# A change to a kernel

A Trainium2 kernel in raw Bass. Each change is traced through the code before it is run; then its result is given, and at the end why.

## The inputs

From the reference program:

~~~python
kernel_name = 'mk_decoder_preln_d1_seqx_r8_495d3c'
~~~

The reference program's inputs, by name, type and shape:

~~~text
x: float32 [4, 256, 256]
ctx_512: float32 [4, 256, 64]
L0_attn_Wqkv: float32 [768, 256]
L0_attn_Wout: float32 [256, 256]
L0_xattn_Wq: float32 [64, 64]
L0_xattn_Wk: float32 [64, 64]
L0_xattn_gamma_raw: float32 []
L0_ffn_gate_w: float32 [256, 64]
L0_ffn_bias: float32 [64]
L0_ffn_w_gate: float32 [64, 256, 96]
L0_ffn_w_up: float32 [64, 256, 96]
L0_ffn_w_down: float32 [64, 96, 256]
L0_ffn_ws_gate: float32 [256, 96]
L0_ffn_ws_up: float32 [256, 96]
L0_ffn_ws_down: float32 [96, 256]
~~~

## The kernel

This version passes the check below. Parts that the changes do not touch are left out, as marked.

~~~python
from contextlib import ExitStack
import numpy as np
import concourse.bass as bass
from concourse import mybir
F32 = mybir.dt.float32
BF16 = mybir.dt.bfloat16
I32 = mybir.dt.int32
ALU = mybir.AluOpType
ACT = mybir.ActivationFunctionType
AX = mybir.AxisListType.X
P = 128
B, S, E = 4, 256, 256
T = B * S
NT = T // P
TPB = S // P
H, D = 16, 16
DC = 64
HC = 4
TOPA = max(1, int(S * 0.3))
NE, KE, FF = 64, 6, 96
NG, KG = 8, 4
CAP = 2 * (2 * 128 * KE // NE)
CP = 64
SCALE = 2.5
NP = NE // 2
EPG = 8
PPG = EPG // 2
NSM = NE // EPG
GROUPS = ((0, 2), (2, 4), (4, 6), (6, 8))
NG2 = len(GROUPS)
RA = 8
RP = 22
ROW = 3 * E // 2
SLOTS = NE * CAP
FAR = 16384
NX = 4
BUNDLES = [(0,), (1,)] + [(p, p + 1) for p in range(2, NP - 2, 2)] + [(NP - 2,), (NP - 1,)]
NB = len(BUNDLES)
HOME = [n for n, pairs in enumerate(BUNDLES) for _ in pairs]
# ... lines 40 to 48 stand in the diff
TERMS_K = (0, 1, 2, 0, 1, 0)
KT = len(TERMS_Q) * D
HPC = P // D
STEPS = [(step[:-1] if step[0] not in "FGZ" else step[0], int(step[-1] if step[0] not in "FGZ" else step[1:])) for step in """
    A1a0 X00 A1a1 X10 A1b0 A1c0 A2a0 A1d0 A1b1 A2b0 A2c0 A2d0 A1c1 X20 A2a1 A2b1 F2 A1a2 A2c1 F28 MT0 A2d1 U00 U10 A1d1
    F3 U20 A1b2 F1 A1c2 F11 U30 U40 A1a3 A1d2 U50 A2a2 MS0 MT1 F13 A2b2 U01 A2c2 A1b3 A2d2 F12 U11 A1c3 A2a3 U21 F5 U31
    ME0 F3 U41 A2b3 F2 A2c3 U51 MS1 A2d3 F6 ME1 F3 A1d3 MT2 F8 D1b0 R0 D1a0 U02 D1c0 F3 U12 D1d0 F4 U22 D1e0 F6 D1a1 U32
    D20 F2 U42 F3 U52 ME2 MS2 MT3 F8 U03 F6 D1b1 D1c1 G9 D3a0 D3b0 U13 V0 G18 U23 F4 D1d1 D1e1 U33 D1a2 G1 F3 U43 P0 D21
# ... lines 57 to 71 left out
S_UNITS = [("S", 0, 0), ("S", 0, 1), ("S", 1, 0), ("S", 1, 1), ("S", 1, 2), ("S", 1, 3)]
T_UNITS = [("T", 1, 0), ("T", 0, 0), ("T", 0, 1), ("T", 1, 1), ("T", 0, 2), ("T", 0, 3)]
AREAS = {"gen": [], "proj": [], "unit": [], "out": []}
USES = {"A1b": ("gen", "xnT"), "A1d": ("gen", "v"), "D1a": ("gen", "aT"), "D1d": ("gen", "onT"), "D1e": ("gen", "att"),
        "D3a": ("gen", "x3T"), "D3b": ("gen", "lg"), "X0": ("proj", "QT"), "X1": ("proj", "KT"), "A1c": ("proj", "qk"), "D1b": ("proj", "otok"),
        "P": ("gen", "pos")}
NORMS = []
for _st, _b in STEPS:
# ... lines 80 to 87 left out
    if _st[0] == "U":
        _n = int(_st[1])
        AREAS["unit"] += [(T_UNITS[_n], _b - 1)] * (_b >= 1) + [(S_UNITS[_n], _b)] * (_b < B)
AREAS["unit"] += [("sg", 0), ("sg", 1), ("sd", 0)]
AREAS["gen"] += [("pos", NG2 - 1)]
AREAS["proj"] += [("sd", 1)]
def nth(area, name):
    return AREAS[area].index(name)
def decoder_kernel(nc, x, cosT, sinT, ctxT, wxT, wqkvT, woT, gamma, gate_w, bias, w_gu, w_dn, ws_gu, ws_dn, out):
    slot_dram = nc.dram_tensor("slot_rows", [SLOTS, ROW], F32, kind="Internal").ap()
    z_dram = nc.dram_tensor("expert_rows", [T * 8, E], F32, kind="Internal").ap()
    with ExitStack() as ctx:
        def sb(name, shape, dt=F32):
            return ctx.enter_context(nc.sbuf_tensor(name, shape, dt))
        def pb(name, shape):
            return ctx.enter_context(nc.psum_tensor(name, shape, F32))
        def sem(name):
            return ctx.enter_context(nc.semaphore(name))
        res = sb("res", [P, NT, E])
        rows = sb("rows", [P, NT, ROW])
        x3 = rows[:, :, 0:E]
        meta = rows[:, :, E:ROW].rearrange("p t (e v) -> p t e v", v=2)
        x3T = sb("x3T", [P, 2, T])
        adj = sb("adj", [P, NT, S])
        ring = sb("ring", [P, RA, 2, 2, 2, FF])
        ring_dn = sb("ring_dn", [P, RA, 2, E])
        identf = sb("identf", [P, P])
        identb = sb("identb", [P, P], BF16)
        tri = sb("tri", [P, P], BF16)
        ones = sb("ones", [P, P], BF16)
        gatew = sb("gatew", [P, 2, NE])
# ... lines 119 to 124 stand in the diff
        mv = sb("mv", [P, 3, TPB, 2])
        st6 = sb("st6", [P, TPB, 6])
        rstd = sb("rstd", [P, 3, TPB])
        srs = sb("srs", [P, TPB])
        gam = sb("gam", [P, 4])
        blank = sb("blank", [P, ROW])
        zero = blank[:, 0:E]
        cexp = sb("cexp", [P, 2])
        shift = sb("shift", [P, 3, TPB])
        grow = sb("grow", [P, TPB])
        nmean = sb("nmean", [P, TPB])
        ARENA = 31744
        arena = sb("arena", [P, ARENA])
        at = {"attention": 0, "moe": 0}
        def cut(phase, *shape, dt=F32):
            n = int(np.prod(shape))
            words = n if dt != BF16 else (n + 1) // 2
            a = arena[:, at[phase]:at[phase] + words]
            at[phase] += words
# ... lines 144 to 152 left out
        cosb = cut(AT, S)
        sinb = cut(AT, S)
        xn = cut(AT, 2, TPB, E)
        xnT = cut(AT, 2, 2, S)
        qkc = cut(AT, 4, S)
        qks = cut(AT, 4, S)
        parts = [cut(AT, 3, 4, S, dt=BF16),
                 ring_dn[:, RA - 6:].rearrange("p r e n -> p (r e n)")[:, 0:6 * S].bitcast(BF16).rearrange("p (j a s) -> p j a s", j=3, a=4)]
        qst1, kst1 = cut(AT, H, S, dt=BF16), cut(AT, H, S, dt=BF16)
        simS = cut(AT, NT, S)
        work = cut(AT, 2, S)
# ... lines 164 to 173 left out
        nmT = cut(AT, S, dt=BF16)
        prob = cut(AT, 6, 1024)
        oT = cut(AT, 4, S)
        otok = cut(AT, TPB, E)
        onT = cut(AT, 2, S)
# ... lines 179 to 185 left out
        MO = "moe"
        score = cut(MO, NT, NE)
        sbias = cut(MO, NT, NE)
        hi1, lo1 = cut(MO, NT * NG, 4), cut(MO, NT * NG, 4)
        hi2, lo2, ta2, tb2 = (cut(MO, NT * NG, 2) for _ in range(4))
        hi3, lo3, ta3, tb3 = (cut(MO, NT * NG, 1) for _ in range(4))
        gsum = cut(MO, NT, 12)
        gtop = cut(MO, NT, 8)
        gpick = cut(MO, NT, 8)
        gout = cut(MO, NT, 12)
        gpen = cut(MO, NT, NG)
        cand = cut(MO, NT, NE + 2)
        etop = cut(MO, NT, 8)
        epick = cut(MO, NT, 8)
        eout = cut(MO, NT, NE + 2)
        selb = cut(MO, 2 * NT - 1, NE, dt=BF16)
        wsel = cut(MO, NT, NE)
        wsum = cut(MO, NT)
        kept = cut(MO, NT, NE)
        goal = cut(MO, NT, NE)
        rank = cut(MO, NT, NE)
        top8 = cut(MO, NT, 8)
        place = cut(MO, NT, 8, dt=I32)
        assert at[MO] <= 7680
# ... lines 210 to 215 stand in the diff
        ssh = yrow[:, 0:T // E].rearrange("p a b -> p (a b)")
        rowi = cut(MO, NP, dt=I32)
        wslot = cut(MO, NP)
        xgT = cut(MO, 2, 2, 2, P)
        act = cut(MO, 2, 2, FF)
# ... lines 221 to 227 stand in the diff
        proj = pb("proj", [P, 1024])
        gen = pb("gen", [P, 512])
        outp = pb("outp", [P, 512])
        genb = gen[:, :].bitcast(BF16)
        x_in = [sem(f"x_in{b}") for b in range(B)]
        ctx_in, gamma_in, rope_in, wqkv_in, wo_in, moe_in = (sem(n) for n in ("ctx_in", "gamma_in", "rope_in", "wqkv_in", "wo_in", "moe_in"))
        stack_in = [sem(f"stack_in{b}") for b in range(B)]
        blank_out = sem("blank_out")
        placed = [sem(f"placed{k}") for k in range(KE)]
        z_zeroed = sem("z_zeroed")
        ring_in = [sem(f"ring_in{i}") for i in range(RP)]
        slots_in = [sem(f"slots_in{i}") for i in range(NX)]
        scattered = [sem(f"scattered{i}") for i in range(NY)]
        z_in = [sem(f"z_in{i}") for i in range(NZ)]
        out_done = [sem(f"out_done{i}") for i in range(NZ)]
        dve_step, act_step, pool_step = sem("dve_step"), sem("act_step"), sem("pool_step")
        full = {a: sem(f"{a}_full") for a in AREAS}
        free = {"gen": sem("gen_free"), "proj": sem("proj_free"), "out": sem("out_free"),
                "unit": [sem("unit_free0"), sem("unit_free1")]}
        ident_ready, pads_ready, const_ready, order_ready, pick_ready, moe_pads = (
            sem(n) for n in ("ident_ready", "pads_ready", "const_ready", "order_ready", "pick_ready", "moe_pads"))
        zero_ready, ones_ready = sem("zero_ready"), sem("ones_ready")
        gamma_sig, gamma_ready, vaug_ready = sem("gamma_sig"), sem("gamma_ready"), sem("vaug_ready")
        var_ready, norm_ready, spread_ready = sem("var_ready"), sem("norm_ready"), sem("spread_ready")
        xn_ready, shuffled, sin_done, roped, part0, rest_ready, part1, part2 = (
            sem(n) for n in ("xn_ready", "shuffled", "sin_done", "roped", "part0", "rest_ready", "part1", "part2"))
        shift_ready, sim_ready, adj_row = (sem(n) for n in ("shift_ready", "sim_ready", "adj_row"))
        x3_ready = sem("x3_ready")
        sel_ready, place_ready = sem("sel_ready"), sem("place_ready")
        sh_act = sem("sh_act")
        index_ready = sem("index_ready")
# ... lines 259 to 265 stand in the diff
            n = nth(area, name)
            if area == "unit":
                eng.wait_ge(free["unit"][n % 2], n // 2 + 1)
            else:
                eng.wait_ge(free[area], n + 1)
        def unit_free(name):
            return free["unit"][nth("unit", name) % 2]
        def unit_at(name):
            return unit[:, nth("unit", name) % 2, :]
        def gate_up_weights(p):
            s = p % RP
            if s < RA:
                return ring[:, s].rearrange("p e c g f -> p e c (g f)")
            return ring2[:, s - RA, 0:8 * FF].rearrange("p (e c n) -> p e c n", e=2, c=2)
        def down_weights(p):
            s = p % RP
            return ring_dn[:, s] if s < RA else ring2[:, s - RA, 8 * FF:].rearrange("p (e n) -> p e n", e=2)
        def probs_at(key):
            return prob[:, T_UNITS.index(key), :]
# ... lines 285 to 289 left out
        def _(sp):
            xv = x.rearrange("(t p) e -> p t e", p=P)
            sp.dma_start(ctxs[0:DC, :], ctxT).then_inc(ctx_in, 16)
            sp.dma_start(wx[0:DC, :, 0:DC], wxT.rearrange("a k n -> k a n")).then_inc(ctx_in, 16)
            sp.dma_start(res[:, 0:TPB, :], xv[:, 0:TPB, :]).then_inc(x_in[0], 16)
            sp.dma_start(wqkv, wqkvT.rearrange("(c p) n -> p c n", p=P)).then_inc(wqkv_in, 16)
            sp.dma_start(cosb, cosT).then_inc(rope_in, 16)
            sp.dma_start(sinb, sinT).then_inc(rope_in, 16)
            sp.dma_start(gam[:, 0:1], gamma.to_broadcast((P, 1))).then_inc(gamma_in, 16)
            for b in range(1, B):
                sp.dma_start(res[:, TPB * b:TPB * b + TPB, :], xv[:, TPB * b:TPB * b + TPB, :]).then_inc(x_in[b], 16)
            sp.dma_start(wo, woT.rearrange("(c p) n -> p c n", p=P)).then_inc(wo_in, 16)
            sp.dma_start(gatew[:, :, :], gate_w.rearrange("(c p) n -> p c n", p=P)).then_inc(moe_in, 16)
            sp.dma_start(wsgu[:, :, :], ws_gu.rearrange("(c p) n -> p c n", p=P)).then_inc(moe_in, 16)
            sp.dma_start(wsdn[:, :], ws_dn).then_inc(moe_in, 16)
            sp.dma_start(biasb[:, :], bias.to_broadcast((P, NE))).then_inc(moe_in, 16)
            def ring_fill(p):
                sp.dma_start(gate_up_weights(p).rearrange("p e c n -> p (e c n)"), w_gu[p]).then_inc(ring_in[p % RP], 16)
                sp.dma_start(down_weights(p)[0:FF].rearrange("p e n -> p (e n)"), w_dn[p]).then_inc(ring_in[p % RP], 16)
            def stack(b, j):
                sp.wait_ge((part0, part1, part2)[j], b + 1)
                for a, dst, terms in ((0, qst, TERMS_Q), (1, kst, TERMS_K)):
                    src = parts[b % 2][:, j, 2 * a:2 * a + 2, :].rearrange("p c s -> p (c s)")
                    for n, term in enumerate(terms):
                        if term == j:
                            to = dst[b % 3][n * D:(n + 1) * D].rearrange("p (g c) s -> p g (c s)", c=2)
                            sp.dma_start(to, src).then_inc(stack_in[b], 16)
            later = {("A2d", 1): range(0, 1), ("A2d", 2): range(1, RA - 6), ("D3a", 1): range(RA - 6, RA + 5), ("D3a", 3): range(RA + 5, RP)}
            for stage, b in STEPS:
                if stage == "A2d":
                    if b >= 3:
                        filled(sp, "unit", (T_UNITS[-1], b - 3))
                    for j in range(3):
                        stack(b, j)
                    if b == B - 1:
                        sp.wait_ge(zero_ready, 1)
                        sp.dma_start(slot_dram.rearrange("(a p) w -> p a w", p=P), blank[:, :].unsqueeze(1).broadcast_to((P, SLOTS // P, ROW))).then_inc(blank_out, 16)
                        zv = z_dram.rearrange("(t p k) n -> t p k n", p=P, k=8)
                        for t in range(NT):
                            sp.dma_start(zv[t, :, 0:KE, :], zero[:, :].unsqueeze(1).broadcast_to((P, KE, E))).then_inc(z_zeroed, 16)
                if (stage, b) == ("D3a", 1):
                    filled(sp, "unit", (T_UNITS[-1], 2))
                    sp.wait_ge(adj_row, B)
                if (stage, b) == ("D3a", B - 1):
                    filled(sp, "gen", ("att", B - 1))
                for p in later.get((stage, b), ()):
                    ring_fill(p)
            def slots(g):
                if g >= NX:
                    sp.wait_ge(xt_full, HOME[PPG * (g - NX + 1) - 1] + 1)
                    sp.wait_ge(index_ready, g - NX + 1)
                slot_half(sp, g, 0)
                if g >= NX:
                    slot_half(sp, g, 1)
            for k in range(KE):
                sp.wait_ge(placed[k], 16 * NT)
            for g in range(NX):
                slots(g)
            for p in range(NP):
                if p % PPG == 0 and p // PPG + NX < NSM:
                    slots(p // PPG + NX)
                if p + RP < NP:
# ... lines 352 to 358 stand in the diff
                t, cols = PIECES[i]
                sp.dma_start(zin[:, i % NZ, :, cols], zv[t, :, 0:KE, cols]).then_inc(z_in[i % NZ], 16)
# ... lines 361 to 370 stand in the diff
            for s in range(NZ):
                sp.wait_ge(out_done[s], 16 * len(range(s, len(PIECES), NZ)))
        @block.tensor
        def _(pe):
            mm = nc.tensor.matmul
            def claim(area, name):
                n = nth(area, name)
                if area == "unit":
                    if n >= 2:
                        pe.wait_ge(free["unit"][n % 2], n // 2)
                elif n >= 1:
                    pe.wait_ge(free[area], n)
            def context_projection(m):
                claim("proj", ("QT", 0) if m == 0 else ("KT", 0))
# ... lines 385 to 387 left out
                for n in range(2):
                    last = mm(proj[:, n * 512:(n + 1) * 512], wx[:, m, :], ctxs[:, n * 512:(n + 1) * 512], start=True, stop=True)
                last.then_inc(full["proj"], 1)
            def similarity():
                emptied(pe, "proj", ("KT", 0))
                for u in range(2):
                    for j in range(4):
                        t = 4 * u + j
                        b = t // TPB
                        last = mm(unit[:, u, j * S:(j + 1) * S], cq[:, t * P:(t + 1) * P], ck[:, b * S:(b + 1) * S], start=True, stop=True)
                    last.then_inc(full["unit"], 1)
            def transpose_norm(b):
# ... lines 400 to 402 left out
                for c in range(2):
                    for t in range(TPB):
                        last = nc.tensor.transpose(gen[:, (2 * c + t) * P:(2 * c + t + 1) * P], xn[:, b % 2, t, c * P:(c + 1) * P], identf[:, :])
                last.then_inc(full["gen"], 1)
            def project_qk(b):
                emptied(pe, "gen", ("xnT", b))
# ... lines 409 to 413 left out
                last.then_inc(full["proj"], 1)
# ... lines 415 to 420 left out
            def s_unit(b, key):
# ... lines 422 to 424 left out
                for j in range(1024 // n):
                    h = 1024 // n * u + j
                    area = unit_at((key, b))[:, j * n:(j + 1) * n]
# ... lines 428 to 430 left out
            def t_unit(b, key):
# ... lines 432 to 434 left out
                for j in range(1024 // w):
                    h = 1024 // w * u + j
                    area = unit_at((key, b))[:, j * w:(j + 1) * w]
# ... lines 438 to 489 left out
            def heads_by_token(b):
# ... lines 491 to 495 left out
                last.then_inc(full["proj"], 1)
# ... lines 497 to 534 left out
            def shared_out(n):
                area, to = (("unit", unit_at(("sd", 0))), ("proj", proj))[n]
                claim(area, ("sd", n))
                emptied(pe, "unit", ("sg", n))
                for j in range(4):
                    t = 4 * n + j
                    last = mm(to[:, j * E:(j + 1) * E], hsh[0:FF, t * P:(t + 1) * P], wsdn[:, :], start=True, stop=True)
                last.then_inc(full[area], 1)
# ... lines 543 to 552 left out
            def keep_clock(n, area=proj):
                for _ in range(n):
                    mm(area[:, 0:384], ones[:, :], ones[:, :].unsqueeze(1).broadcast_to((P, 3, P)), start=True, stop=True)
            def tokens_in(n):
                if n >= 2:
                    pe.wait_ge(xt_free, n - 1)
                for j, p in enumerate(BUNDLES[n]):
# ... lines 560 to 562 left out
                    for c in range(2):
                        at = (n % 2) * 512 + j * E + c * P
                        last = nc.tensor.transpose(unit[:, 0, at:at + P], xg[:, g % NX, q, c * P:(c + 1) * P], identf[:, :])
                last.then_inc(xt_full, 1)
            def gate_up(n):
                if n == 0:
                    pe.wait_ge(moe_pads, 1)
                pe.wait_ge(xt_free, n + 1)
                if n >= 2:
                    pe.wait_ge(hid_ready, n - 1)
                for j, p in enumerate(BUNDLES[n]):
                    pe.wait_ge(ring_in[p % RP], 32 * (p // RP + 1))
                    at = (n % 2) * 512 + j * E
                    for c in range(2):
                        for e in range(2):
                            last = mm(unit[CP * e:CP * e + CP, 1, at:at + 2 * FF], xgT[:, n % 2, j, c, CP * e:CP * (e + 1)],
                                      gate_up_weights(p)[:, e, c], start=(c == 0), stop=(c == 1), tile_position=(0, CP * e))
                last.then_inc(gu_full, 1)
            def hidden(n):
                pe.wait_ge(hid_ready, n + 1)
                if n >= 1:
                    pe.wait_ge(ht_free, n)
                for j, _ in enumerate(BUNDLES[n]):
                    last = nc.tensor.transpose(outp[0:FF, j * P:(j + 1) * P], hid[:, n % 2, j, :], identf[:, :])
                last.then_inc(ht_full, 1)
            def down(n):
                pe.wait_ge(ht_free, n + 1)
                if n >= 2:
                    pe.wait_ge(y_free, BUNDLES[n - 2][-1] + 1)
                for j, p in enumerate(BUNDLES[n]):
                    at = (n % 2) * 512 + j * E
                    for e in range(2):
                        last = mm(proj[CP * e:CP * e + CP, at:at + E], hidT[0:FF, n % 2, j, CP * e:CP * (e + 1)],
                                  down_weights(p)[0:FF, e, :], start=True, stop=True, tile_position=(0, CP * e))
# ... lines 597 to 599 left out
                   "D1a": adjacency_turned, "D1b": heads_by_token, "D1d": heads_by_dim, "D1e": project_out,
                   "D3a": transpose_x3, "D3b": router, "P": positions, **{f"U{n}": units(n) for n in range(6)}}
            pe.wait_ge(ones_ready, 1)
            keep_clock(WARM_IN)
            for stage, b in STEPS:
                if stage in run:
                    run[stage](b)
            positions(NG2 - 1)
# ... lines 608 to 617 stand in the diff
                if 0 <= n - 1 < NB:
                    gate_up(n - 1)
                if 0 <= n - 3 < NB:
# ... lines 621 to 641 stand in the diff
            act_fn = nc.scalar.activation
            def link(ins):
                steps[0] += 1
                ins.then_inc(act_step, 1)
                sc.wait_ge(act_step, steps[0])
            def copy_ctx(name, dst):
                filled(sc, "proj", (name, 0))
                nc.scalar.copy(dst, proj[:, :]).then_inc(free["proj"], 1)
            def similarity():
                sc.wait_ge(gamma_in, 16)
                act_fn(gam[:, 1:2], gam[:, 0:1], ACT.Sigmoid).then_inc(gamma_sig, 1)
                for u in range(2):
                    filled(sc, "unit", ("sim", u))
                    nc.scalar.copy(simS[:, 4 * u:4 * u + 4, :].rearrange("p t s -> p (t s)"), unit[:, u, :]).then_inc(sim_ready, 1)
                    act_fn(adj[:, 4 * u:4 * u + 4, :].rearrange("p t s -> p (t s)"), unit[:, u, :], ACT.Sigmoid,
                           scale=1.0 / (HC * (DC // HC) ** 0.5)).then_inc(free["unit"][u], 1)
            def spread(dst, src, kind, b):
                k = int(kind[2]) - 1
                sc.wait_ge(norm_ready, NORMS.index((kind, b)) + 1)
# ... lines 661 to 663 left out
            def rows_of(b):
                return res[:, TPB * b:TPB * b + TPB, :]
            def norm1(b):
                if b >= 2:
                    filled(sc, "gen", ("xnT", b - 2))
                spread(xn[:, b % 2], rows_of(b), "ln1", b).then_inc(xn_ready, 1)
            def mixing(b):
                if b == 0:
                    sc.wait_ge(gamma_ready, 1)
                sc.wait_ge(norm_ready, NORMS.index(("ln2", b)) + 1)
                for t in range(TPB):
                    ins = act_fn(mix[:, t, :], adj[:, TPB * b + t, :], ACT.Identity, bias=shift[:, 1, t:t + 1], scale=gam[:, 3:4])
                ins.then_inc(spread_ready, 1)
            def moe_input(b):
                spread(x3[:, TPB * b:TPB * b + TPB, :], rows_of(b), "ln3", b).then_inc(x3_ready, 1)
            def norm_dims(b):
                filled(sc, "gen", ("xnT", b))
                nc.scalar.copy(xnT[:, b % 2].rearrange("p c s -> p (c s)"), gen[:, :]).then_inc(free["gen"], 1)
            def values(b):
                filled(sc, "gen", ("v", b))
                if b == 0:
                    sc.wait_ge(vaug_ready, 1)
                if b >= 3:
                    filled(sc, "out", (1, b - 3))
                nc.scalar.copy(vaug[:, b % 3, :, :, 0:D], gen[:, :].rearrange("p (t h d) -> p t h d", t=TPB, h=H)).then_inc(free["gen"], 1)
            def first_part(b):
                sc.wait_ge(roped, b + 1)
                if b >= 2:
                    sc.wait_ge(stack_in[b - 2], 16 * 2 * len(TERMS_Q))
                nc.scalar.copy(parts[b % 2][:, 0], qkc).then_inc(part0, 1)
            def second_part(b):
                sc.wait_ge(rest_ready, b + 1)
                nc.scalar.copy(parts[b % 2][:, 1], qkc).then_inc(part1, 1)
            def head_outputs(b, half):
# ... lines 698 to 700 left out
                nc.scalar.copy(oT[:, 2 * half:2 * half + 2, :].rearrange("p g s -> p (g s)"), outp[:, :]).then_inc(free["out"], 1)
# ... lines 702 to 721 left out
            def output_dims(b):
                filled(sc, "gen", ("onT", b))
                nc.scalar.copy(onT.rearrange("p c s -> p (c s)"), gen[:, :]).then_inc(free["gen"], 1)
            def x3_dims(b):
                moe_input(b)
                filled(sc, "gen", ("x3T", b))
                nc.scalar.copy(x3T[:, :, b * S:(b + 1) * S], gen[:, :].rearrange("p (c s) -> p c s", c=2)).then_inc(free["gen"], 1)
            def scores(b):
                if b == 0:
                    filled(sc, "gen", ("v", B - 1))
                filled(sc, "gen", ("lg", b))
                act_fn(score[:, TPB * b:TPB * b + TPB, :], gen[:, 0:TPB * NE].rearrange("p (t e) -> p t e", t=TPB), ACT.Sigmoid).then_inc(free["gen"], 1)
            def shared_silu(n):
                filled(sc, "unit", ("sg", n))
                act_fn(ssh[0:FF, n * 512:(n + 1) * 512], unit_at(("sg", n))[0:FF, 0:512], ACT.Silu).then_inc(sh_act, 1)
# ... lines 737 to 744 left out
            for k in range(KE):
                sc.wait_ge(placed[k], 16 * NT)
            for g in range(NX):
                slot_half(sc, g, 1)
            for m in range(NB + 3):
                if 0 <= m - 1 < NB:
                    n = m - 1
                    k = len(BUNDLES[n])
                    sc.wait_ge(gu_full, n + 1)
                    if n >= 2:
                        sc.wait_ge(hid_ready, n - 1)
                    gates = unit[:, 1, (n % 2) * 512:(n % 2) * 512 + k * E].rearrange("p (j w) -> p j w", j=k)
                    act_fn(act[:, n % 2, 0:k, :], gates[:, :, 0:FF], ACT.Silu).then_inc(act_ready, 1)
                if 0 <= m - 3 < NB:
                    n = m - 3
                    sc.wait_ge(y_full, n + 1)
                    for j, q in enumerate(BUNDLES[n]):
                        if q >= NY:
                            sc.wait_ge(scattered[q % NY], 16 * (q // NY))
# ... lines 764 to 772 stand in the diff
            def link(ins):
                steps[0] += 1
                ins.then_inc(pool_step, 1)
                gp.wait_ge(pool_step, steps[0])
            pool = nc.gpsimd
            link(pool.memset(cexp[:, 0:1], -0.5))
            link(pool.memset(identf[:, :], 0.0))
            pool.affine_select(out=identf[:, :], in_=identf[:, :], compare_op=ALU.not_equal, fill=1.0,
                               base=0, pattern=[[-1, P]], channel_multiplier=1).then_inc(ident_ready, 1)
            gp.wait_ge(ident_ready, 1)
            def inverse_root(kind, b):
                n = NORMS.index((kind, b))
                k = int(kind[2]) - 1
                gp.wait_ge(var_ready, n + 1)
                if b >= 1:
                    gp.wait_ge({"ln1": xn_ready, "ln2": spread_ready, "ln3": x3_ready}[kind], b)
                pool.tensor_scalar(nmean[:, :], mv[:, k, :, 0], -1.0, None, ALU.mult)
                link(pool.tensor_scalar(srs[:, :], mv[:, k, :, 1], EPS, None, ALU.add))
                link(pool.tensor_tensor(rstd[:, k, :], srs[:, :], cexp[:, 0:1].broadcast_to((P, TPB)), ALU.pow))
                if kind == "ln2":
                    link(pool.tensor_scalar(rstd[:, k, :], rstd[:, k, :], gam[:, 2:3], None, ALU.mult))
                    link(pool.tensor_scalar(grow[:, :], rstd[:, k, :], 1.0, None, ALU.add))
                pool.tensor_tensor(shift[:, k, :], nmean[:, :], rstd[:, k, :], ALU.mult).then_inc(norm_ready, 1)
                gp.wait_ge(norm_ready, n + 1)
            def constants():
                link(pool.memset(vaug.rearrange("p a t h d -> p (a t h d)"), 0.0))
                pool.memset(vaug[:, :, :, :, D:D + 1].rearrange("p a t h o -> p (a t h) o"), 1.0).then_inc(vaug_ready, 1)
                gp.wait_ge(vaug_ready, 1)
                link(pool.tensor_copy(identb[:, :], identf[:, :]))
                link(pool.memset(masks, 0.0))
                link(pool.affine_select(out=masks, in_=masks, compare_op=ALU.is_ge, fill=NEG, base=0,
                                        pattern=[[-1, P]], channel_multiplier=1))
                link(pool.memset(masksT, 0.0))
                link(pool.affine_select(out=masksT, in_=masksT, compare_op=ALU.is_ge, fill=NEG, base=0,
                                        pattern=[[1, P]], channel_multiplier=-1))
                link(pool.memset(nmp, 0.0))
                link(pool.memset(sel, 0.0))
                for j in range(3):
                    end = pool.affine_select(out=sel, in_=sel, compare_op=ALU.not_equal, fill=1.0, base=-16 * j,
                                             pattern=[[-1, H], [0, P]], channel_multiplier=1)
# ... lines 813 to 815 left out
            def gamma_constants():
                gp.wait_ge(gamma_sig, 1)
                link(pool.tensor_scalar(gam[:, 2:3], gam[:, 1:2], -1.0, 1.0, ALU.mult, ALU.add))
                pool.tensor_scalar(gam[:, 3:4], gam[:, 1:2], 0.5, None, ALU.mult).then_inc(gamma_ready, 1)
                gp.wait_ge(gamma_ready, 1)
                link(pool.memset(blank[:, :], 0.0))
                pool.memset(blank[:, E:ROW].rearrange("p (e v) -> p e v", v=2)[:, :, 1], float(FAR)).then_inc(zero_ready, 1)
            def moe_constants():
                link(pool.memset(tri[:, :], 1.0))
                link(pool.affine_select(out=tri[:, :], in_=tri[:, :], compare_op=ALU.is_ge, fill=0.0, base=-1,
                                        pattern=[[1, P]], channel_multiplier=-1))
# ... lines 827 to 830 left out
                gp.wait_ge(order_ready, 1)
            def times_sin(b):
                if b == 0:
                    return
                gp.wait_ge(shuffled, b)
                pool.tensor_tensor(qks, qks, sinb.unsqueeze(1).broadcast_to((P, 4, S)), ALU.mult).then_inc(sin_done, 1)
            def rope_sum(b):
                if b >= 1:
                    gp.wait_ge(sin_done, b + 1)
                    emptied(gp, "proj", ("qk", b))
                    pool.tensor_tensor(qkc, qkc, qks, ALU.add).then_inc(roped, 1)
            def first_rest(b):
                if b >= 1:
                    gp.wait_ge(part0, b + 1)
                    pool.tensor_tensor(qkc, qkc, parts[b % 2][:, 0], ALU.subtract).then_inc(rest_ready, 1)
            def third_part(b):
                if b >= 1:
                    gp.wait_ge(part1, b + 1)
# ... lines 849 to 853 left out
            def routing_constants(_):
                filled(gp, "gen", ("v", B - 1))
                gp.wait_ge(stack_in[B - 1], 16 * 2 * len(TERMS_Q))
                filled(gp, "unit", (T_UNITS[-1], 1))
# ... lines 858 to 862 left out
            last_slot = gp.to_reg(SLOTS - 1)
            last_row = gp.to_reg(T * 8 - 1)
            placements = [(t, k) for t in range(NT) for k in range(KE)]
            def place_rows(n):
                if n and len(placements) == NT * KE:
                    gp.wait_ge(blank_out, 16)
                for _ in range(min(n, len(placements))):
                    t, k = placements.pop(0)
                    gp.wait_ge(place_ready, [t0 <= t < t1 for t0, t1 in GROUPS].index(True) + 1)
# ... lines 872 to 874 left out
            run = {"V": routing_constants, "Z": lambda n: place_rows(min(n, len(placements) - TPB * KE)), "A1a": lambda b: inverse_root("ln1", b), "A2a": times_sin, "A2b": rope_sum, "A2c": first_rest, "A2d": third_part,
# ... lines 876 to 881 left out
            place_rows(NT * KE - TPB * KE - (NT * KE - len(placements)))
            gp.wait_ge(x3_ready, B)
            filled(gp, "gen", ("att", B - 1))
            link(pool.memset(xgT, 0.0))
            link(pool.memset(rowi, FAR))
            pool.memset(wslot, 0.0).then_inc(moe_pads, 1)
            place_rows(TPB * KE)
            def scatter(p):
                gp.wait_ge(y_free, p + 1)
# ... lines 891 to 898 stand in the diff
            steps = [0]
            v = nc.vector
            def mark(ins):
                steps[0] += 1
                ins.then_inc(dve_step, 1)
                return steps[0]
            def need(n):
                ve.wait_ge(dve_step, n)
            def link(ins):
                need(mark(ins))
            def adjacency():
                rounds = (TOPA - 1) // 8
                col = (TOPA - 1) % 8
                for t in range(0, NT, 2):
                    ve.wait_ge(sim_ready, t // 4 + 1)
                    last = [0, 0]
                    for r in range(rounds + 1):
                        for i in range(2):
                            if last[i]:
                                need(last[i])
                            last[i] = mark(v.max(best[:, i, :], simS[:, t + i, :] if r == 0 else work[:, i, :]))
                            yield t
                        for i in range(2):
                            if r < rounds:
                                need(last[i])
                                last[i] = mark(v.match_replace(work[:, i, :], best[:, i, :], simS[:, t + i, :] if r == 0 else work[:, i, :], NEG))
                                yield t
                    emptied(ve, "unit", ("sim", t // 4))
                    for i in range(2):
                        need(last[i])
                        ins = v.scalar_tensor_tensor(adj[:, t + i, :], simS[:, t + i, :], best[:, i, col:col + 1], adj[:, t + i, :], ALU.is_ge, ALU.mult)
                        if i == 0:
                            end = mark(ins)
                    ins.then_inc(adj_row, 1)
                    need(end)
# ... lines 934 to 942 left out
            def stats(kind, b, src):
                k = int(kind[2]) - 1
                if NORMS.index((kind, b)):
                    ve.wait_ge(var_ready, NORMS.index((kind, b)))
# ... lines 947 to 967 left out
            def rope_products(b):
# ... lines 969 to 978 left out
                v.tensor_tensor(qkc, pv, cosb.unsqueeze(1).broadcast_to((P, 4, S)), ALU.mult).then_inc(free["proj"], 1)
                if b == 0:
                    need(done)
                    v.tensor_tensor(qks, qks, sinb.unsqueeze(1).broadcast_to((P, 4, S)), ALU.mult).then_inc(sin_done, 1)
            def rope_sum(b):
# ... lines 984 to 987 left out
                v.tensor_tensor(qkc, qkc, qks, ALU.add).then_inc(roped, 1)
# ... lines 989 to 996 left out
            def shifts_turned(b):
                if b >= 1:
# ... lines 999 to 1001 left out
                    v.tensor_copy(nmT, genb[:, 0:S]).then_inc(free["gen"], 1)
# ... lines 1003 to 1025 left out
            def add_transposed(b):
                filled(ve, "gen", ("aT", b))
                v.tensor_tensor(adj_of(b), adj_of(b), gen[:, :].rearrange("p (t e) -> p t e", t=TPB), ALU.add).then_inc(free["gen"], 1)
            def head_average(b):
# ... lines 1030 to 1034 left out
                v.tensor_tensor(otok.rearrange("p t (h d) -> p t h d", d=D), ov[:, :, :, 0:D],
                                rec.unsqueeze(3).broadcast_to((P, TPB, H, D)), ALU.mult).then_inc(free["proj"], 1)
            def attention_residual(b):
                filled(ve, "gen", ("att", b))
                v.tensor_tensor(rows_of(b), rows_of(b), gen[:, :].rearrange("p (t e) -> p t e", t=TPB), ALU.add).then_inc(free["gen"], 1)
                emptied(ve, "gen", ("att", b))
                stats("ln2", b, rows_of(b))
            def mixing(b):
                ve.wait_ge(norm_ready, NORMS.index(("ln2", b)) + 1)
                ve.wait_ge(spread_ready, b + 1)
# ... lines 1045 to 1049 left out
            def routing(n):
# ... lines 1051 to 1054 left out
                if n == 0:
                    ve.wait_ge(stack_in[B - 1], 16 * 2 * len(TERMS_Q))
# ... lines 1057 to 1139 left out
                done = mark(v.tensor_tensor(goal[:, ts], goal[:, ts], kept[:, ts], ALU.mult))
                yield
                v.tensor_tensor_scan(fl(rank[:, ts]), fl(keep[:, 0:nt, :]), fl(kept[:, ts]), 0.0, ALU.mult, ALU.add).then_inc(free["gen"], 1)
                yield
                need(done)
                for t in range(t0, t1):
                    done = mark(v.max(top8[:, t, :], goal[:, t, :]))
                    yield
                emptied(ve, "gen", ("pos", n))
                v.tensor_tensor(meta[:, ts, :, 1], rank[:, ts], tok8[:, ts].unsqueeze(2).broadcast_to((P, nt, NE)), ALU.add)
                yield
                need(done)
                v.tensor_scalar(place[:, ts], top8[:, ts], -1.0, float(FAR), ALU.mult, ALU.add).then_inc(place_ready, 1)
                yield
            routers = [routing(n) for n in range(NG2)]
# ... lines 1155 to 1160 left out
            def shared_hidden(n):
                ve.wait_ge(sh_act, n + 1)
                cols = slice(n * 512, (n + 1) * 512)
                v.tensor_tensor(hsh[0:FF, cols], ssh[0:FF, cols], unit_at(("sg", n))[0:FF, 512:1024], ALU.mult).then_inc(unit_free(("sg", n)), 1)
            def shared_add(n):
                area, of = (("unit", unit_at(("sd", 0))), ("proj", proj[:, :]))[n]
                filled(ve, area, ("sd", n))
                r = res[:, 4 * n:4 * n + 4, :].rearrange("p t e -> p (t e)")
                v.tensor_tensor(r, r, of, ALU.add).then_inc(free["proj"] if n else unit_free(("sd", 0)), 1)
            def slot_meta(g):
                ve.wait_ge(slots_in[g % NX], 32 * (g // NX + 1))
                if g == 0:
                    ve.wait_ge(moe_pads, 1)
                cols = slice(PPG * g, PPG * (g + 1))
                for e in range(2):
                    first = (g % NX) * PPG * ROW + E + 2 * (EPG * g + e)
                    some = arena[CP * e:CP * e + CAP, first:first + PPG * (ROW + 4)].rearrange("p (q w) -> p q w", q=PPG)
# ... lines 1178 to 1183 stand in the diff
                   "D2": mixing, "R": route_next, **{f"U{n}": maxima(n) for n in range(6)}}
            for stage, b in STEPS:
                if stage == "F":
                    fill(b)
                if stage == "G":
                    route_some(b)
                if stage == "D1a":
                    while at_tile[0] < TPB * (b + 1):
                        fill(1)
                if stage in run:
                    run[stage](b)
            for _ in routers[NG2 - 1]:
                pass
# ... lines 1197 to 1202 stand in the diff
                    ve.wait_ge(xt_full, m + 1)
                    if m >= 2:
                        ve.wait_ge(gu_full, m - 1)
                    if m == 0:
                        ve.wait_ge(moe_pads, 1)
                    v.tensor_copy(xgT[:, m % 2, 0:k].rearrange("p j c (e s) -> p (j c e) s", e=2)[:, :, 0:CAP],
                                  unit[:, 0, (m % 2) * 512:(m % 2) * 512 + k * E].rearrange("p (a s) -> p a s", a=4 * k)[:, :, 0:CAP]).then_inc(xt_free, 1)
                if 0 <= m - 1 < NB:
# ... lines 1211 to 1216 left out
                    v.tensor_tensor(hid[:, n % 2, 0:k, :], act[:, n % 2, 0:k, :], gates[:, :, FF:2 * FF], ALU.mult).then_inc(hid_ready, 1)
                if 0 <= m - 2 < NB:
                    n = m - 2
                    k = len(BUNDLES[n])
                    ve.wait_ge(ht_full, n + 1)
                    if n >= 2:
                        ve.wait_ge(y_full, n - 1)
                    v.tensor_copy(hidT[0:FF, n % 2, 0:k].rearrange("p j s -> p (j s)"), outp[0:FF, 0:k * P]).then_inc(ht_free, 1)
                if m < NB:
# ... lines 1226 to 1242 stand in the diff
    inv = 1.0 / np.float32(10000.0) ** (np.arange(0, D, 2, dtype=np.float32) / np.float32(D))
    ang = np.outer(np.arange(S, dtype=np.float32), inv.astype(np.float32)).astype(np.float32)
    ang = np.concatenate([ang, ang], axis=-1).T
    sign = np.where(np.arange(D) % 2 == 0, -1.0, 1.0).astype(np.float32)[:, None]
    cos, sin = np.cos(ang).astype(np.float32), (np.sin(ang) * sign).astype(np.float32)
    return np.repeat(cos, HPC, axis=0), np.repeat(sin, HPC, axis=0)
def kernel(x, ctx_512, L0_attn_Wqkv, L0_attn_Wout, L0_xattn_Wq, L0_xattn_Wk, L0_xattn_gamma_raw, L0_ffn_gate_w, L0_ffn_bias,
           L0_ffn_w_gate, L0_ffn_w_up, L0_ffn_w_down, L0_ffn_ws_gate, L0_ffn_ws_up, L0_ffn_ws_down):
# ... lines 1251 to 1257 left out
    gu = _np.stack([a(L0_ffn_w_gate), a(L0_ffn_w_up)], axis=2).reshape(NP, 2, 2, P, 2, FF)
    ins = {
        "x": a(x).reshape(T, E),
        "cosT": cos, "sinT": sin,
        "ctxT": a(ctx_512).reshape(T, DC).T,
        "wxT": _np.stack([a(L0_xattn_Wq).T, a(L0_xattn_Wk).T]),
        "wqkvT": _np.concatenate([w.reshape(HPC, 2, D, E).transpose(1, 2, 0, 3).reshape(E, E) for w in wqk] + [a(L0_attn_Wqkv)[2 * E:]]).T,
        "woT": a(L0_attn_Wout).T,
# ... lines 1266 to 1268 left out
        "w_gu": gu.transpose(0, 3, 1, 2, 4, 5).reshape(NP, P, 8 * FF),
        "w_dn": a(L0_ffn_w_down).reshape(NP, 2, FF, E).transpose(0, 2, 1, 3).reshape(NP, FF, 2 * E),
# ... lines 1271 to 1279 left out
    args.append(nc.dram_tensor("out_0", (T, E), _mybir.dt.float32, kind="ExternalOutput").ap())
# ... lines 1281 to 1283 left out
~~~

## The check

Each version is built for the chip and then run in the instruction-level simulator with its race detector on. The run must end, and the outputs must be finite and agree with the reference within bounds. A version can fail by a data race, a semaphore race, a deadlock, NaN or inf, wrong values, a read of memory that it has not written, or a refusal by the build. The simulator fills memory that was never written with NaN and refuses most reads of bytes that still belong to an earlier tile.

## Change 1, to the kernel above

~~~diff
--- before.py
+++ after.py
@@ -40,9 +40,9 @@
 NY = 8
 NZ = 8
 PIECES = [(t, slice(0, E)) for t in range(NT - 1)] + [(NT - 1, slice(0, E // 2)), (NT - 1, slice(E // 2, E))]
-BY_PE = (1, 4, 6)
-BY_DVE = tuple(i for i in range(len(PIECES)) if i not in BY_PE)
-WARM_IN, WARM, WARM_OUT = 10, 30, 18
+NQ = 4
+NS = NP - NQ
+WARM_IN, WARM = 10, 30
 EPS = 1e-5
 NEG = -1e30
 TERMS_Q = (0, 0, 0, 1, 1, 2)
@@ -119,6 +119,9 @@
         wsgu = sb("wsgu", [P, 2, 2 * FF])
         wsdn = sb("wsdn", [FF, E])
         biasb = sb("biasb", [P, NE])
+        slot_token = sb("slot_token", [P, NQ])
+        row_tile = sb("row_tile", [P, NQ], I32)
+        count = adj[:, 0:T // S, :].rearrange("p t s -> p (t s)")
         ebase = sb("ebase", [P, NE])
         tok8 = sb("tok8", [P, NT])
         keep = sb("keep", [P, 4, NE])
@@ -210,6 +213,7 @@
         xg = arena[:, 0:NX * PPG * ROW].rearrange("p (x q w) -> p x q w", x=NX, q=PPG)
         at[MO] = NX * PPG * ROW + PPG * (ROW + 4)
         base = at[MO]
+        hot = arena[:, 0:NQ * T].rearrange("p (q t) -> p q t", q=NQ)
         ring2 = cut(MO, RP - RA, 2 * 2 * 2 * FF + 2 * E)
         hsh = cut(MO, T)
         yrow = cut(MO, NY, E)
@@ -221,7 +225,7 @@
         hid = cut(MO, 2, 2, FF)
         hidT = cut(MO, 2, 2, P)
         assert at[MO] <= ARENA
-        at[MO] = base
+        at[MO] = base + (NP - RP - RA) * (8 * FF + 2 * E)
         zin = cut(MO, NZ, KE, E)
         fin = cut(MO, NZ, E)
         unit = pb("unit", [P, 2, 1024])
@@ -259,7 +263,7 @@
         xt_full, xt_free, gu_full, act_ready, hid_ready, ht_full, ht_free, y_full, y_free = (
             sem(n) for n in ("xt_full", "xt_free", "gu_full", "act_ready", "hid_ready", "ht_full", "ht_free",
                              "y_full", "y_free"))
-        fin_ready, sum_full, sum_free = sem("fin_ready"), sem("sum_full"), sem("sum_free")
+        fin_ready, count_ready, hot_ready, last_full = sem("fin_ready"), sem("count_ready"), sem("hot_ready"), sem("last_full")
         def filled(eng, area, name):
             eng.wait_ge(full[area], nth(area, name) + 1)
         def emptied(eng, area, name):
@@ -352,7 +356,7 @@
                     sp.wait_ge(y_full, HOME[p] + 1)
                     ring_fill(p + RP)
             for s in range(NY):
-                sp.wait_ge(scattered[s], 16 * (NP // NY))
+                sp.wait_ge(scattered[s], 16 * len(range(s, NS, NY)))
             zv = z_dram.rearrange("(t p k) n -> t p k n", p=P, k=8)
             ov = out.rearrange("(t p) e -> t p e", p=P)
             def rows_in(i):
@@ -361,10 +365,7 @@
             for i in range(NZ):
                 rows_in(i)
             for i, (t, cols) in enumerate(PIECES):
-                if i in BY_PE:
-                    sp.wait_ge(sum_free, BY_PE.index(i) + 1)
-                else:
-                    sp.wait_ge(fin_ready, BY_DVE.index(i) + 1)
+                sp.wait_ge(fin_ready, i + 1)
                 sp.dma_start(ov[t, :, cols], fin[:, i % NZ, cols]).then_inc(out_done[i % NZ], 16)
                 if i + NZ < len(PIECES):
                     rows_in(i + NZ)
@@ -608,10 +609,12 @@
             shared_in(0)
             shared_in(1)
             shared_out(0)
+            shared_out(1)
             emptied(pe, "unit", ("sd", 0))
             emptied(pe, "unit", ("sg", 1))
             pe.wait_ge(placed[KE - 3], 16 * NT)
-            keep_clock(WARM)
+            keep_clock(WARM, outp)
+            emptied(pe, "proj", ("sd", 1))
             for n in range(NB + 3):
                 if n < NB:
                     tokens_in(n)
@@ -621,21 +624,16 @@
                     down(n - 3)
                 if 0 <= n - 2 < NB:
                     hidden(n - 2)
+            pe.wait_ge(hot_ready, NQ)
+            pe.wait_ge(xt_free, NB)
+            pe.wait_ge(hid_ready, NB)
             pe.wait_ge(y_free, NP)
-            shared_out(1)
-            pe.wait_ge(ht_free, NB)
-            keep_clock(WARM_OUT, outp)
-            emptied(pe, "gen", ("pos", NG2 - 1))
-            emptied(pe, "proj", ("sd", 1))
-            for n, i in enumerate(BY_PE):
-                t, cols = PIECES[i]
-                pe.wait_ge(z_in[i % NZ], 16 * (i // NZ + 1))
-                if n >= 2:
-                    pe.wait_ge(sum_free, n - 1)
-                area = (gen, outp)[n % 2][:, 0:E]
-                for k in range(KE):
-                    mm(area, identf[:, :], zin[:, i % NZ, k, cols], start=(k == 0), stop=False)
-                mm(area, identf[:, :], res[:, t, cols], start=False, stop=True).then_inc(sum_full, 1)
+            for t in range(NT):
+                to = unit[:, t // 4, t % 4 * E:(t % 4 + 1) * E]
+                mm(to, identf[:, :], res[:, t, :], start=True, stop=False)
+                for q in range(NQ):
+                    last = mm(to, hot[:, q, t * P:(t + 1) * P], yrow[:, (NS + q) % NY, :], start=False, stop=(q == NQ - 1))
+                last.then_inc(last_full, 1)
         @block.scalar
         def _(sc):
             steps = [0]
@@ -764,9 +762,6 @@
                         sc.wait_ge(index_ready, q // PPG + 1)
                         at = (n % 2) * 512 + j * E
                         act_fn(yrow[:, q % NY, :], proj[:, at:at + E], ACT.Copy, scale=wslot[:, q:q + 1]).then_inc(y_free, 1)
-            for n, i in enumerate(BY_PE):
-                sc.wait_ge(sum_full, n + 1)
-                nc.scalar.copy(fin[:, i % NZ, :], (gen, outp)[n % 2][:, 0:E]).then_inc(sum_free, 1)
         @block.gpsimd
         def _(gp):
             steps = [0]
@@ -891,8 +886,10 @@
                 pool.indirect_dma_start(out=z_dram, out_offset=bass.IndirectOffsetOnAxis(ap=rowi[:, p:p + 1], axis=0),
                                         in_=yrow[:, p % NY, :], in_offset=None, bounds_check=last_row,
                                         oob_is_err=False).then_inc(scattered[p % NY], 16)
+            gp.wait_ge(spread_ready, B)
+            pool.iota(count, pattern=[[1, T]], base=0, channel_multiplier=0, allow_small_or_imprecise_dtypes=True).then_inc(count_ready, 1)
             gp.wait_ge(z_zeroed, 16 * NT)
-            for p in range(NP):
+            for p in range(NS):
                 scatter(p)
         @block.vector
         def _(ve):
@@ -1178,6 +1175,13 @@
                     v.tensor_copy(wslot[CP * e:CP * e + CAP, cols], some[:, :, 0])
                     ins = v.tensor_copy(rowi[CP * e:CP * e + CAP, cols], some[:, :, 1])
                 ins.then_inc(index_ready, 1)
+            def last_tokens():
+                ve.wait_ge(index_ready, NSM)
+                ve.wait_ge(count_ready, 1)
+                need(mark(v.tensor_scalar(row_tile[:, :], rowi[:, NS:], 3, None, ALU.arith_shift_right)))
+                need(mark(v.tensor_copy(slot_token[:, :], row_tile[:, :])))
+            def one_hot(q):
+                v.tensor_scalar(hot[:, q, :], count, slot_token[:, q:q + 1], None, ALU.is_equal).then_inc(hot_ready, 1)
             pads()
             run = {"A1a": norm1_stats, "A2a": rope_products, "A2b": rope_sum, "A2c": first_rest, "A2d": third_part,
                    "MT": shifts_turned, "MS": shift_parts, "D1a": add_transposed, "D1c": head_average, "D1e": attention_residual,
@@ -1197,6 +1201,7 @@
             shared_hidden(0)
             shared_hidden(1)
             shared_add(0)
+            shared_add(1)
             for m in range(NB + 3):
                 if m < NB:
                     k = len(BUNDLES[m])
@@ -1226,17 +1231,20 @@
                     for p in BUNDLES[m]:
                         if p % PPG == 1:
                             slot_meta(p // PPG)
-            shared_add(1)
-            for i in BY_DVE:
-                t, cols = PIECES[i]
+                        if p == NS + 1:
+                            last_tokens()
+                if NB - 3 <= m < NB - 3 + NQ:
+                    one_hot(m - NB + 3)
+            for i, (t, cols) in enumerate(PIECES):
                 ve.wait_ge(z_in[i % NZ], 16 * (i // NZ + 1))
                 if i >= NZ:
                     ve.wait_ge(out_done[i % NZ], 16 * (i // NZ))
                 z = zin[:, i % NZ]
+                ve.wait_ge(last_full, t + 1)
                 half = mark(v.tensor_tensor(z[:, 0:3, cols], z[:, 0:3, cols], z[:, 3:6, cols], ALU.add))
                 need(half)
                 pair = mark(v.tensor_tensor(z[:, 0, cols], z[:, 0, cols], z[:, 1, cols], ALU.add))
-                rest = mark(v.tensor_tensor(z[:, 2, cols], z[:, 2, cols], res[:, t, cols], ALU.add))
+                rest = mark(v.tensor_tensor(z[:, 2, cols], z[:, 2, cols], unit[:, t // 4, t % 4 * E:(t % 4 + 1) * E][:, cols], ALU.add))
                 need(rest)
                 v.tensor_tensor(fin[:, i % NZ, cols], z[:, 0, cols], z[:, 2, cols], ALU.add).then_inc(fin_ready, 1)
 def rope_tables():
~~~

### Trace

1. Hunks in order.
 - Constants: `BY_PE`, `BY_DVE` and `WARM_OUT` go; `NQ = 4` and `NS = 28` come.
 - SBUF: `slot_token` and `row_tile` are added; `count` is a view of `adj[:, 0:4, :]`.
 - Arena: `hot` covers words 0..4095; `zin`/`fin` move.
 - Semaphores: `sum_full`/`sum_free` go; `count_ready`, `hot_ready`, `last_full` come.
 - SP: the `scattered` targets change, and the output wait is `fin_ready` only.
 - PE: `shared_out(1)` moves ahead of the expert loop, the clock warming goes to `outp`, and a tail writes eight tiles into `unit`.
 - ACT: the copies of sums go.
 - Pool: adds an iota and 28 scatters instead of 32.
 - DVE: adds `last_tokens`, `one_hot`, an early `shared_add(1)`, and a `unit` read in the output loop.

2. SBUF space. The named tensors that are printed, other than the arena, come to about 85.5 KB: res 8192, rows 12288, x3T 8192, adj 8192, ring 24576, ring_dn 16384, and small ones near 7.6 KB. The arena is 126976. The sum is 212448 bytes, or about 212608 with small tensors rounded to 32. Two new tensors add 64, giving 212672, under about 212,800. It fits by about 150 bytes.

3. Does the moved `zin` overwrite live weights? base = 6144 + 1552 = 7696. `NP - RP - RA` = 2, so `zin` starts at 7696 + 2560 = 10256, ends at 22544, and `fin` ends at 24592. `ring2` slot j starts at 7696 + 1280j. Pairs 30 and 31 have p % 22 = 8 and 9, hence slots 0 and 1, which end at 10256 exactly. Slots 2..13 hold pairs 10..21. SP waits for scatters through 27, each behind `y_free` and so behind `down`. `hsh` starts at 25616. Nothing live is touched.

4. `scattered` counts: `len(range(s, 28, 8))` is 4 for s = 0..3 and 3 for s = 4..7, 28 in all. ACT for q = 28..31 waits `scattered[4..7]` for 16*3 = 48, which scatters 20..23 complete. No wait asks for a scatter that was removed.

5. Does `hot` overwrite `xg` still in use? It covers group slots 0, 1 and part of 2 (3072..4607). Groups 4, 5 and 6 hold pairs 16..27 there. NB = 18, bundle 15 is (28, 29). `one_hot(0)` runs at m = 15, after `ve.wait_ge(xt_full, m + 1)` = 16, so the transposes of pairs through 29 are finished. Group 7 occupies 4608 and up. `slot_meta(6)` ran on DVE at m = 13 and had waited for its DMAs. The overlap closes.

6. `last_tokens`: `p == NS + 1` is 29, at m = 15, just after `slot_meta(7)` raises `index_ready` to 8. No circular wait. `rowi` holds rank plus `tok8`, and an empty slot holds 16384. Shift by 3 gives 2048 for an empty slot, outside 0..1023. Lines defining `tok8` are left out; `z_dram` has eight rows per token and `KE` = 6 are read, so row >> 3 names the token. The int32-to-fp32 copy is exact; `need(mark(...))` orders the copy after the shift and `one_hot` after the copy. Shift input and output are both int32, and the Trainium skill states that shifts act on raw lane bits.

7. Who writes `count`? Pool iota, into fp32, values 0..1023, before `count_ready`. It overwrites adj for b = 0, 1. `gp.wait_ge(spread_ready, B)` covers the ACT readers in `mixing`. The unprinted part of DVE `mixing` may read adj; but Pool has already passed `place_rows` for the last group, which DVE signals after those stages. Closed for the printed order.

8. `shared_out(1)` early: PE claims proj, waits for `("sg", 1)` emptied, writes proj, and DVE runs `shared_add(1)` right after `shared_add(0)`. PE then has `emptied(pe, "proj", ("sd", 1))` before `down(0)` writes proj. Warming in `outp` does not touch proj while DVE reads it. Both the deadlock and the overwrite are excluded here.

9. PE tail values. `pe.wait_ge(xt_free, NB)`, `hid_ready` and `y_free` release `unit[:, 0]`, `unit[:, 1]` and the y rows. `yrow[:, (28 + q) % 8, :]` is slots 4..7, matching ACT's `q % NY`. lhsT is [128 slots, 128 tokens], rhs [128 slots, 256], so the product is the token sum. Rows of z that are read but never scattered are zeros. Pad partitions of `hot` are 0 and of `yrow` finite. Each group starts with `start=True` and closes before the next, so clearing the bank's bits loses no data. The arithmetic is right.

10. Who reads `unit` while PE writes it? PE: `to = unit[:, t // 4, t % 4 * E:(t % 4 + 1) * E]`, `last.then_inc(last_full, 1)` per tile. A bank is 512 fp32, so tiles 0 and 1 share a bank, and so do 2 and 3, 4 and 5, 6 and 7. DVE for i = 0: `ve.wait_ge(last_full, t + 1)` is 1, then `rest` reads `unit[:, 0, 0:256]`. Having raised `last_full` to 1, PE goes straight on to tile 1 at `unit[:, 0, 256:512]`, the same bank and all four quadrants. No PE wait stands between tiles, and DVE does not wait for 2.

11. Can the two meet in time? `half` adds 768 fp32 elements and `pair` 256, roughly 1.4 µs, before `rest`. Tile 1 is five 256-column fp32 matmuls, a span that can well reach into that, if z arrives early. SP starts the z loads after scatter 27, while bundles 15..17 still go through PE, so arrival before the tail is plausible. The Trainium skill's PSUM page says a TensorE write and a VectorE read in one bank and quadrant collide even at disjoint columns, and that semaphores must guard by bank. The odd tile's reads (t = 1) have no such partner, since PE is then in another bank; even tiles 0, 2, 4, 6 do. The replaced code put its sums into `gen` and `outp` alternately, one bank each, with `sum_free` guarding reuse; that guard has gone.

12. The rest of the output loop: the last two pieces read halves of tile 7; `fin` slot 0 is reused at i = 8 behind `out_done[0]`; one PSUM operand only in `rest`. Nothing further there.

13. Weighing: the values, aliases, counts and waits hold by bytes. What stays open is the even-tile DVE read against PE's write of the odd tile in one bank, ordered by nothing. The forecast is a PSUM bank conflict reported as a race; the chance of passing lies in the check tracking bytes only or the timing keeping the two apart.

Verdict before the run: it fails with a data race (chance of passing: 36 in 100).

### Result

The version failed with a data race.

~~~text
PsumBankConflict: PSUM bank conflict (core 0): DVE READ(unit) and the earlier PE WRITE(unit) both use PSUM bank 0, partitions 0-31, and nothing orders them: the earlier instruction is PE instruction #1338 and engine DVE is only synchronized with PE instructions through #1333.
Prior Instruction I-2007 :  PE Matmult out=[dt.float32@unit_set+256:[[2048, 128], [1, 256]]] in=[dt.float32@arena_set+28432:[[31744, 128], [1, 256]], dt.float32@arena_set+3200:[[31744, 128], [1, 128]]] start_tensor_calc=False stop_tensor_calc=True tile_size=(128, 128) tile_position=(0, 0)  update:S[last_full]++1
Current Instruction I-3881 : DVE TensorTensor out=[dt.float32@arena_set+10768:[[31744, 128], [1, 256]]] in=[dt.float32@arena_set+10768:[[31744, 128], [1, 256]], dt.float32@unit_set:[[2048, 128], [1, 256]]] op=AluOpType.add  update:S[dve_step]++1
~~~

## Trying a fix

Step 10 found it: PE #1338, writing `unit` from 256, is tile 1's last matmul; DVE I-3881 reads tile 0 from the same bank, synchronized only through #1333. `last_full` must cover both tiles of a bank before DVE reads either, for all four pairs.

~~~diff
--- before.py
+++ after.py
@@ -1241,5 +1241,5 @@
                     ve.wait_ge(out_done[i % NZ], 16 * (i // NZ))
                 z = zin[:, i % NZ]
-                ve.wait_ge(last_full, t + 1)
+                ve.wait_ge(last_full, t // 2 * 2 + 2)
                 half = mark(v.tensor_tensor(z[:, 0:3, cols], z[:, 0:3, cols], z[:, 3:6, cols], ALU.add))
                 need(half)
~~~

For t = 0..7 the targets become 2, 2, 4, 4, 6, 6, 8, 8, so every bank is finished before DVE reads it, and PE writes only later banks. Eight increments come, so no target is out of reach, and no PE wait in the tail depends on this loop. No space changes. The remaining risk is a fault in the later pieces or in the values, which the stop at the first piece hid; the traced arithmetic makes that small. Chance of passing: 89 in 100.

The patched version passed the check.

The run confirms that the bank conflict is gone and that the rest passes in the simulator; the patched version was not run on a chip. The patch cures the fault. The wait stands ahead of `half` and `pair`, which do not read `unit`, so for an even tile these also wait for its odd neighbour. The one line covers all four banks.

## Why change 1 failed

The rule that decides is the Trainium skill's PSUM page: engines are kept apart by bank and quadrant, even at disjoint columns. Before the change, `sum_full` before each read, separate banks for consecutive sums and `sum_free` before reuse kept PE and ACT apart.

On a chip the page gives `PSUM_COLLISION` and mostly wrong data for the reader if the accesses overlap in time.

The trace in hindsight. Steps 10 and 11 decided it, and they hold. The addresses in the message agree with recounts: `arena_set+28432` is 7696 + 17920 + 1024 + 7*256, `yrow` slot 7; `arena_set+3200` is 3*1024 + 128, `hot` for q = 3, tile 1; `arena_set+10768` is 10256 + 2*256, `z[:, 2]`.

The result settles the doubt in step 13 whether the check tracks only bytes: it objects by bank, for want of order. The patched version settles, for the simulator, the values and the aliases of `hot` and `zin`. Step 6 rested on left-out `tok8` lines; step 7 could not see what the unprinted part of DVE `mixing` reads, and rested on its place before the last `place_ready`.

To carry over. When a change lets one engine access PSUM while another goes on working there, map both onto 512-column fp32 banks and 32-partition quadrants. Check that any two accesses by different engines to one bank and quadrant, reads included, are ordered one way or the other, even where they touch different tiles.
